# A change to a kernel

A Trainium2 kernel in raw Bass. Each change is traced through the code before it is run; then its result is given, and at the end why.

## The inputs

From the reference program:

~~~python
kernel_name = 'mk_hybrid_d1_jaxref_r4_6f4303'
~~~

The reference program's inputs, by name, type and shape:

~~~text
L0_attn_a_x: float32 [2, 2048, 256]
L0_attn_a_Wk: float32 [256, 256]
L0_attn_a_Wv: float32 [256, 256]
L0_attn_a_Wq: float32 [256, 256]
L0_attn_a_Wout: float32 [256, 256]
L0_attn_a_W0: float32 [256, 256]
L0_attn_a_W1: float32 [256, 256]
L0_attn_a_Wg_decay: float32 [1, 256]
L0_attn_a_bg_decay: float32 [1]
L0_attn_a_Wg_lr: float32 [1, 256]
L0_attn_a_bg_lr: float32 [1]
L0_attn_a_Wg_mom: float32 [1, 256]
L0_attn_a_bg_mom: float32 [1]
L0_attn_b_W_dq: float32 [256, 64]
L0_attn_b_W_uq: float32 [64, 256]
L0_attn_b_W_dkv: float32 [256, 64]
L0_attn_b_W_uk: float32 [64, 256]
L0_attn_b_W_uv: float32 [64, 256]
L0_attn_b_W_o: float32 [256, 256]
L0_ffn_gamma: float32 [256]
L0_ffn_beta: float32 [256]
L0_ffn_w_q: float32 [2048, 256]
L0_ffn_keys: float32 [8, 64, 2, 128]
L0_ffn_key_in: float32 [4096, 256]
L0_ffn_key_out: float32 [4096, 256]
~~~

## The kernel

This version passes the check below. Parts that the changes do not touch are left out, as marked.

~~~python
from contextlib import ExitStack
import concourse.bass as bass
from concourse import mybir
F32, F16, BF16 = mybir.dt.float32, mybir.dt.float16, mybir.dt.bfloat16
U16 = mybir.dt.uint16
ALU, ACT, AX = mybir.AluOpType, mybir.ActivationFunctionType, mybir.AxisListType
P = 128
D = 256
DH = D // P
BATCH, SEQ = 2, 2048
T = BATCH * SEQ
BLK = 512
BT = BLK // P
NBLK = T // BLK
# ... lines 15 to 17 left out
ONE = 1
# ... lines 19 to 29 left out
def newton_reciprocal(nc, chain, out, root, var_eps, tmp):
    chain.link(nc.vector.reciprocal(out, root))
# ... lines 32 to 37 left out
def layer_norm_pass(nc, sem, tag, x_dram, xt_dram, ident_dram, feature_stats=None, xln_dram=None,
                    prefetch=None, last_loads=None, last_root=None, last_statistics=None):
    with ExitStack() as ctx:
# ... lines 41 to 57 left out
        n_it = NBLK // LNB
# ... lines 59 to 68 left out
        def _(sp):
# ... lines 70 to 89 left out
            for u in range(LNB):
                sp.wait_ge(xln_ready, ONE + NBLK - LNB + u + 1)
                stores(NBLK - LNB + u, u)
# ... lines 93 to 97 left out
            for u in range(2):
                sp.wait_ge(xt_stored[u], ONE + 16 * NBLK // 2 * NK)
                if xln_dram is not None:
                    sp.wait_ge(xln_stored[u], ONE + 16 * NBLK // 2)
# ... lines 102 to 114 left out
        def _(act):
            def root(b, u):
                act.wait_ge(var_ready, ONE + b + 1)
                nc.scalar.activation(rstd[:, u, :], var_eps[:, u, :], ACT.Sqrt).then_inc(root_ready, 1)
# ... lines 119 to 124 left out
            with act.Fori(0, n_it) as i:
                root(i * LNB, 0)
                for u in range(LNB):
                    if u + 1 < LNB:
                        root(i * LNB + u + 1, u + 1)
# ... lines 130 to 133 left out
        def _(dve):
            def statistics(b, u, chain):
                for t in range(BT):
                    chain.mark(nc.vector.bn_stats(ln_stats[:, u, t, :], xin[u][:, t, :]))
                chain.wait()
                nc.vector.memset(gate[:, u:u + 1], 0.0)
                for t in range(BT):
                    chain.mark(nc.vector.bn_aggr(mv[:, u, t, :], ln_stats[:, u, t, :]))
                chain.wait()
                nc.vector.tensor_scalar_add(var_eps[:, u, :], mv[:, u, :, 1], LN_EPS).then_inc(var_ready, 1)
# ... lines 144 to 146 left out
            def normalise(b, u, k):
                two_before(dve, xt_ready, b, u)
                if xln_dram is not None:
                    dve.wait_ge(xln_stored[u % 2], ONE + k * 16)
                for t in range(BT):
                    last = nc.vector.tensor_scalar(xln[u % 2][:, t, :], xin[u][:, t, :], mv[:, u, t, 0:1], rstd[:, u, t:t + 1],
                                                   ALU.subtract, ALU.mult)
                last.then_inc(xln_ready, 1)
# ... lines 155 to 159 left out
            with dve.Fori(0, n_it) as i:
                chain = Chain(dve, steps, i * LN_LINKS)
                for u in range(LNB + 2):
                    b = i * LNB + u
                    if 1 <= u <= LNB:
                        deviations(b - 1, u - 1, chain)
                        normalise(b - 1, u - 1, i * (LNB // 2) + (u - 1) // 2)
                    if u < LNB:
# ... lines 168 to 170 left out
                        statistics(b, u, chain)
# ... lines 172 to 174 left out
            if last_statistics is not None:
                dve.wait_ge(counted, ONE + NBLK)
# ... lines 177 to 206 left out
def product_key_memory(nc, sem, tag, x_dram, y_dram, xt_dram, ident_dram, wct_dram, kin_dram, kout_dram, gamma, beta):
    with ExitStack() as ctx:
# ... lines 209 to 230 left out
        with ExitStack() as first:
            def fb(name, shape, dt=F32):
                return first.enter_context(nc.sbuf_tensor(tag + name, shape, dt))
            bn_st, bn_mv = fb("bn_st", [P, DH, NBLK, 6]), fb("bn_mv", [P, DH, 2])
# ... lines 235 to 265 left out
def routed_experts(nc, sem, tag, x_dram, y_dram, xt_dram, ident, xt_in, wct, kin_t, kout, scale, shift, consts_loaded,
                   xt_loaded, weights_loaded, kout_loaded, hidden):
    with ExitStack() as ctx:
# ... lines 269 to 471 left out
        def _(act):
            def normalise(c):
                act.wait_ge(xt_loaded, ONE + c * 16 + 16)
                above(act, sim_ready, 2 * c)
                for dh in range(DH):
                    last = nc.scalar.activation(xn[:, dh, :], xt_in[:, dh, :], ACT.Identity,
                                                bias=shift[:, dh:dh + 1], scale=scale[:, dh:dh + 1])
                last.then_inc(xn_ready, 1)
# ... lines 480 to 504 left out
            def one(c, slot):
                nxt = exists(c + 1)
                for s in range(NS):
# ... lines 508 to 511 left out
                    if s == XT_AT and exists(c + 2):
                        normalise(c + 2)
# ... lines 514 to 527 left out
            normalise(0)
# ... lines 529 to 531 left out
            for g in range(NG):
                gelu(0, 0, g)
                if g == NG // 2:
                    normalise(1)
# ... lines 536 to 1177 left out
def neural_memory(nc, sem, x_dram, y_dram, xln_dram, xt_dram, ident_dram, Wk, Wv, Wq, Wout, W0, W1, gate_w, gate_b, experts):
    with ExitStack() as ctx:
# ... lines 1180 to 1183 left out
        feature_stats = sb("feature_stats", (P, DH, NBLK, 6))
# ... lines 1185 to 1205 left out
def attention_project(nc, sem, x_dram, qk_dram, v_dram, ident_dram, W_dq, W_dkv, W_uq, W_uk, W_uv):
    with ExitStack() as ctx:
# ... lines 1208 to 1241 left out
        def _(sp):
# ... lines 1243 to 1247 left out
            for i, w in enumerate((W_dq, W_dkv)):
                sp.dma_start(down[:, :, i * DC:(i + 1) * DC], w.rearrange("(h p) c -> p h c", p=P)).then_inc(weights, 16)
            load(1)
            sp.wait_ge(up_zero, ONE + 3)
            sp.dma_start(up["q"][0:DC, :], W_uq).then_inc(weights, 16)
            sp.dma_start(up["k"][DC:P, :], W_uk).then_inc(weights, 16)
            sp.dma_start(up["v"][DC:P, :], W_uv).then_inc(weights, 16)
            load(2)
            for n in range(NCH):
                b, j, u = n // per, n % per, n % 2
                if u == 0 and n // 2 + XIN < NBLK:
                    load(n // 2 + XIN)
                sp.wait_ge(s["v_copied"], ONE + n + 1)
                groups = NU // BATCH
                dst = v_dram[b * groups:(b + 1) * groups, :, j * 2 * HG * VC:(j + 1) * 2 * HG * VC].rearrange("g p c -> p g c")
                sp.dma_start(dst, v[u][:].rearrange("p g t h c -> p g (t h c)")).then_inc(stored[u], 16)
                for k, name in enumerate("qk"):
                    sp.wait_ge(s["third_" + name], ONE + n + 1)
                    for h in range(DH):
                        dst = qk_dram[k, :, b * D + h * P:b * D + (h + 1) * P, j * CH:(j + 1) * CH].rearrange("a r t -> r a t")
                        sp.dma_start(dst, parts[name][u][:, :, h, :]).then_inc(stored[u], 16)
            for u in range(2):
                sp.wait_ge(stored[u], ONE + STORES * NCH // 2)
        @block.gpsimd
        def _(pool):
            for n in "qkv":
                nc.gpsimd.memset(up[n][:], 0.0).then_inc(up_zero, 1)
            for n in range(NCH):
                u = n % 2
                for name in "qk":
                    pool.wait_ge(s["second_" + name], ONE + n + 1)
                    nc.gpsimd.tensor_tensor(parts[name][u][:, 2, :, :], rest[name][u][:], parts[name][u][:, 1, :, :],
                                            ALU.subtract).then_inc(s["third_" + name], 1)
        @block.tensor
        def _(pe):
            def transpose(n):
                pe.wait_ge(s["xln_ready"], ONE + n // 2 + 1)
                above(pe, s["xt_copied"], n)
                for t in range(2):
                    for h in range(DH):
                        last = nc.tensor.transpose(p_xt[:, h, t * P:(t + 1) * P],
                                                   xln[n // 2 % 2][:, n % 2 * 2 + t, h * P:(h + 1) * P], ident[:])
                last.then_inc(s["xt_ready"], 1)
            def compress(n):
                pe.wait_ge(s["xt_copied"], ONE + n + 1)
                above(pe, s["c_copied"], n - 1)
                for h in range(DH):
                    last = nc.tensor.matmul(p_c[n % 2][:, 0:CH], down[:, h, :], xt[n % 2][:, h, :], start=h == 0, stop=h == DH - 1)
                last.then_inc(s["c_ready"], 1)
            pe.wait_ge(ident_loaded, ONE + 16)
            transpose(0)
            pe.wait_ge(weights, ONE + 80)
            compress(0)
            transpose(1)
            for n in range(NCH):
                u = n % 2
                if n + 2 < NCH:
                    transpose(n + 2)
                if n + 1 < NCH:
                    compress(n + 1)
                pe.wait_ge(s["c_copied"], ONE + n + 1)
                for name in "qk":
                    above(pe, s["rest_" + name], n - 1)
                    for h in range(DH):
                        last = nc.tensor.matmul(p_up[name][u][:, h, :], up[name][:, h * P:(h + 1) * P], ct[u][:], start=True, stop=True)
                    last.then_inc(s[name + "_ready"], 1)
                above(pe, s["v_copied"], n)
                for t in range(2):
                    last = nc.tensor.matmul(p_v[:, t, :], ct[u][:, t * P:(t + 1) * P], up["v"][:], start=True, stop=True)
                last.then_inc(s["v_ready"], 1)
        @block.scalar
        def _(act):
            def root(m):
                act.wait_ge(s["var_ready"], ONE + m + 1)
                nc.scalar.activation(rstd[m % 2][:], var_eps[m % 2][:], ACT.Sqrt).then_inc(s["root_ready"], 1)
            def copy_xt(n):
                act.wait_ge(s["xt_ready"], ONE + n + 1)
                above(act, s["c_ready"], n - 1)
                nc.scalar.copy(xt[n % 2][:], p_xt[:]).then_inc(s["xt_copied"], 1)
            def copy_compressed(n):
# ... lines 1328 to 1335 stand in the diff
            act.wait_ge(v_ones, ONE + 2)
            for n in range(NCH):
                u = n % 2
                if n + 2 < NCH:
                    copy_xt(n + 2)
                above(act, stored[u], n // 2 * STORES)
                for name in "qk":
                    act.wait_ge(s[name + "_ready"], ONE + n + 1)
                    nc.scalar.mul(parts[name][u][:, 0, :, :], p_up[name][u][:], scale[name]).then_inc(s["first_" + name], 1)
                if n + 1 < NCH:
                    copy_compressed(n + 1)
                act.wait_ge(s["v_ready"], ONE + n + 1)
                for t in range(2):
                    last = nc.scalar.copy(v[u][:, :, t, :, 0:DK], p_v[:, t, :].rearrange("p (g h c) -> p g h c", h=HG, c=DK))
                last.then_inc(s["v_copied"], 1)
# ... lines 1351 to 1358 stand in the diff
            def statistics(m):
                dve.wait_ge(x_loaded[m % XIN], ONE + (m // XIN + 1) * 16)
                above(dve, s["xln_ready"], m - 1)
                for t in range(BT):
                    chain.mark(nc.vector.bn_stats(ln_stats[m % 2][:, t, :], xin[m % XIN][:, t, :]))
                chain.wait()
                nc.vector.memset(gate[:], 0.0)
                for t in range(BT):
                    chain.mark(nc.vector.bn_aggr(mv[m % 2][:, t, :], ln_stats[m % 2][:, t, :]))
                chain.wait()
                nc.vector.tensor_scalar_add(var_eps[m % 2][:], mv[m % 2][:, :, 1], LN_EPS).then_inc(s["var_ready"], 1)
            def normalise(m):
                dve.wait_ge(s["root_ready"], ONE + m + 1)
                chain.link(newton_reciprocal(nc, chain, rstd[m % 2][:], rstd[m % 2][:], var_eps[m % 2][:], ln_tmp))
                above(dve, s["xt_ready"], 2 * (m - 1))
                for t in range(BT):
                    last = nc.vector.tensor_scalar(xln[m % 2][:, t, :], xin[m % XIN][:, t, :], mv[m % 2][:, t, 0:1],
                                                   rstd[m % 2][:, t:t + 1], ALU.subtract, ALU.mult)
                last.then_inc(s["xln_ready"], 1)
            for u in range(2):
                nc.vector.memset(v[u][:, :, :, :, DK:DK + 1].rearrange("p g t h c -> p (g t h) c"), 1.0).then_inc(v_ones, 1)
            statistics(0)
# ... lines 1381 to 1388 stand in the diff
                    nc.vector.scalar_tensor_tensor(rest[name][u][:], p_up[name][u][:], scale[name], parts[name][u][:, 0, :, :],
# ... lines 1390 to 1398 stand in the diff
    unit_weight = float(sum(weight)) / NU
    def block_pieces(n, qb):
        return [("max", n, h, qt, kb) for h in range(HG) for qt in range(STEP * qb, STEP * qb + STEP) for kb in range(qb + 1)]
    def cost(piece):
        kind, n, h, qt, kb = piece
        return piece_columns(qt, kb) + 120
    blocks = [(n, qb) for n in range(NU) for qb in range(QB)]
    starts = [steps.index((n, qb, 0)) for n, qb in blocks]
    ends = [s + STEP * qb + STEP - 1 for s, (n, qb) in zip(starts, blocks)]
    pieces = [p for b in blocks for p in block_pieces(*b)]
    unit_cost = float(sum(map(cost, pieces))) / NU
    last_of = {}
    for k, (_, n, h, qt, kb) in enumerate(pieces):
        last_of[n * QB + qt // STEP] = k
    AHEAD = 2
    first, one = last_of[AHEAD - 1] + 1, last_of[0] + 1
    prologue = pieces[:one] + [("r", 0)] + pieces[one:one + 3] + [("m", 0)] + pieces[one + 3:first]
    k, done, passed = first, sum(map(cost, pieces[:first])) / unit_cost, 0.0
    begin, turns, reduced, closed = done, [], [], list(range(1, AHEAD))
    for g in range(len(steps)):
        passed += weight[g] / unit_weight
        target = min(begin + CATCH_UP * passed, LEAD + passed)
        here = [("m", b) for b in reduced]
        front = [("r", b) for b in closed]
        reduced, closed = closed, []
        fresh = []
        while k < len(pieces) and done + cost(pieces[k]) / unit_cost / 2 < target:
            fresh.append(pieces[k])
            done += cost(pieces[k]) / unit_cost
            if k in last_of.values():
                closed.append(pieces[k][1] * QB + pieces[k][3] // STEP)
            k += 1
        turns.append(here + fresh[:1] + front + fresh[1:])
    assert k == len(pieces) and not closed and not reduced
    for b, e in enumerate(ends[:-1]):
        turns[e + 2].append(("o", b))
    for g, here in enumerate(turns):
        for turn in here:
            assert turn[0] != "m" or g + 3 <= starts[turn[1]], (g, turn)
    return steps, turns, starts, ends, prologue
def attention_units(nc, sem, qk_dram, v_dram, ao_dram, ident_dram):
    steps, turns, starts, ends, prologue = attention_plan()
    NST, SLOTS, ROWS = len(steps), 3, HG * STEP
    with ExitStack() as ctx:
        def sb(name, shape, dt=F32):
            return ctx.enter_context(nc.sbuf_tensor("at_" + name, shape, dt))
        def pb(name, shape):
            return ctx.enter_context(nc.psum_tensor("at_" + name, shape, F32))
        ident, identb = sb("ident", [P, P]), sb("identb", [P, P], BF16)
        mask_rows, mask_cols = sb("mask_rows", [P, P], BF16), sb("mask_cols", [P, P], BF16)
        q = [sb(f"q{i}", [P, HG, SEQ], BF16) for i in range(SLOTS)]
        k = [sb(f"k{i}", [P, HG, SEQ], BF16) for i in range(SLOTS)]
        v = [sb(f"v{i}", [P, QT, HG, VC]) for i in range(SLOTS)]
        prob = [sb(f"prob{i}", [P, HG, BLK]) for i in range(2)]
        part_max, row_max = [sb(f"part_max{i}", [P, ROWS, QB]) for i in range(QB)], sb("row_max", [P, P])
        m_rows, m_rest = sb("m_rows", [ROWS, M_ROWS, P], BF16), sb("m_rest", [ROWS, P])
        out_t, recip = sb("out_t", [P, BLK]), sb("recip", [P, STEP, HG])
        ao = [sb(f"ao{i}", [P, STEP, GD]) for i in range(2)]
        gate = sb("gate", [P, 1])
        p_s = [pb(f"p_s{i}", [P, 2, BLK]) for i in range(2)]
        p_o = pb("p_o", [P, BLK])
        p_ring = [pb(f"p_ring{i}", [P, BLK]) for i in range(RING)]
        names = ("ident_loaded", "made", "mask_zero", "turn_ready", "turn_taken", "row_max_ready", "m_steps", "m_ready",
                 "m_loaded", "s_ready", "prob_ready", "pv_done", "out_copied", "ao_steps", "ao_ready", "ones_set", "floor_set", "p_o_zero",
                 "row_zero")
        s = {n: sem("at_" + n) for n in names}
        loaded = [sem(f"at_loaded{i}") for i in range(SLOTS)]
        v_loaded = sem("at_v_loaded")
        first_loaded = [sem(f"at_first_loaded{i}") for i in range(QB)]
        stored = [sem(f"at_stored{i}") for i in range(2)]
        N_LOADS = 2 * len(PAIRS) + 1
        block = ctx.enter_context(nc.Block())
        def above(eng, what, value):
            if value > 0:
                eng.wait_ge(what, ONE + value)
        def unit_loaded(eng, n):
            eng.wait_ge(loaded[n % SLOTS], ONE + (n // SLOTS + (n % SLOTS != 0)) * 16 * N_LOADS)
        @block.gpsimd
        def _(pool):
            nc.gpsimd.memset(mask_rows[:], 0.0).then_inc(s["mask_zero"], 1)
# ... lines 1479 to 1655 left out
        def _(dve):
# ... lines 1657 to 1686 left out
            def normalise(b):
                nonlocal number
                dve.wait_ge(s["turn_ready"], ONE + number + 1)
                bank = p_ring[number % RING][:].rearrange("p (t h c) -> p t h c", t=STEP, h=HG)
                nc.vector.reciprocal(recip[:], bank[:, :, :, DK]).then_inc(s["ao_steps"], 1)
                above(dve, stored[b % 2], b // 2 * 16)
                dve.wait_ge(s["ao_steps"], ONE + b + 1)
                nc.vector.tensor_tensor(ao[b % 2][:].rearrange("p t (h c) -> p t h c", h=HG), bank[:, :, :, 0:DK],
                                        recip[:].unsqueeze(3).to_broadcast([P, STEP, HG, DK]), ALU.mult).then_inc(s["turn_taken"], 1)
                dve.wait_ge(s["turn_taken"], ONE + number + 1)
                nc.vector.memset(gate[:], 0.0).then_inc(s["ao_ready"], 1)
                number += 1
            def take_turns(of_step):
                for turn in of_step:
                    if turn[0] == "o":
                        normalise(turn[1])
# ... lines 1703 to 1719 left out
            normalise(len(ends) - 1)
# ... lines 1721 to 1746 left out
                sp.wait_ge(turned[u], ONE + i + 1)
                load_rows(u, b, j)
            def finish(u, i, last=False):
                sp.wait_ge(y_ready[u], ONE + i + 1)
                if not last:
                    load_x(u, i + 1)
                sp.dma_start(yout[:, bass.ds(i * 4 + u * 2, 2), :], y[u][:]).then_inc(y_stored[u], 16)
            def step(i, first, second):
                next_rows(1, i, *first)
                finish(0, i)
                next_rows(0, i + 1, *second)
                finish(1, i)
            for u in range(2):
                load_rows(u, 0, 0)
                load_x(u, 0)
            next_rows(0, 0, 0, 1)
            for b in range(BATCH):
                with sp.Fori(0, n_it - 2) as j:
                    step(b * n_it + j, (b, j + 1), (b, j + 2))
                if b + 1 < BATCH:
                    step(b * n_it + n_it - 2, (b, n_it - 1), (b + 1, 0))
                    step(b * n_it + n_it - 1, (b + 1, 0), (b + 1, 1))
            next_rows(1, BATCH * n_it - 2, BATCH - 1, n_it - 1)
            for i in (BATCH * n_it - 2, BATCH * n_it - 1):
                for u in range(2):
                    finish(u, i, last=i == BATCH * n_it - 1)
            for u in range(2):
                sp.wait_ge(y_stored[u], ONE + 16 * BATCH * n_it)
        @block.tensor
        def _(pe):
            def turn(u, i):
                pe.wait_ge(rows_loaded[u], ONE + i * 32 + 32)
                pe.wait_ge(copied[u], ONE + i)
                for h in range(DH):
                    for t in range(2):
                        last = nc.tensor.transpose(p_t[u][:, h, t * P:(t + 1) * P],
                                                   rows[u][:, t, :, :].rearrange("p g c -> p (g c)")[:, h * P:(h + 1) * P], ident[:])
                last.then_inc(turned[u], 1)
            def product(u, i):
                pe.wait_ge(copied[u], ONE + i + 1)
                pe.wait_ge(y_ready[u], ONE + i)
                for t in range(2):
                    for h in range(DH):
                        last = nc.tensor.matmul(p_y[u][:, t, :], rows_t[u][:, h, t * P:(t + 1) * P], wo[:, h, :],
                                                start=h == 0, stop=h == DH - 1)
                last.then_inc(summed[u], 1)
            pe.wait_ge(consts, ONE + 32)
            turn(0, 0)
            with pe.Fori(0, BATCH * n_it - 1) as i:
                turn(1, i)
                product(0, i)
                turn(0, i + 1)
                product(1, i)
            turn(1, BATCH * n_it - 1)
            product(0, BATCH * n_it - 1)
            product(1, BATCH * n_it - 1)
        @block.scalar
        def _(act):
            with act.Fori(0, BATCH * n_it) as i:
                for u in range(2):
                    act.wait_ge(turned[u], ONE + i + 1)
                    act.wait_ge(summed[u], ONE + i)
                    nc.scalar.copy(rows_t[u][:], p_t[u][:]).then_inc(copied[u], 1)
        @block.vector
        def _(dve):
            with dve.Fori(0, BATCH * n_it) as i:
                for u in range(2):
                    dve.wait_ge(summed[u], ONE + i + 1)
                    dve.wait_ge(x_loaded[u], ONE + i * 16 + 16)
                    dve.wait_ge(y_stored[u], ONE + i * 16)
                    nc.vector.tensor_tensor(y[u][:], p_y[u][:], x[u][:], ALU.add).then_inc(y_ready[u], 1)
def attention(nc, sem, x_dram, y_dram, qk_dram, v_dram, ao_dram, ident_dram, W_dq, W_uq, W_dkv, W_uk, W_uv, W_o):
    with ExitStack() as ctx:
        attention_project(nc, sem, x_dram, qk_dram, v_dram, ident_dram, W_dq, W_dkv, W_uq, W_uk, W_uv)
        attention_units(nc, sem, qk_dram, v_dram, ao_dram, ident_dram)
        attention_output(nc, sem, x_dram, y_dram, ao_dram, ident_dram, W_o)
class StageSemaphores:
    def __init__(self, nc):
        self.nc, self.sems = nc, []
    def __enter__(self):
# ... lines 1827 to 1833 stand in the diff
            self.nc.all_engine_barrier()
            self.nc.clear_and_free_semaphores(self.sems)
            self.nc.all_engine_barrier()
def hybrid_block(nc, a, out):
    def scratch(name, shape, dt=F32):
        return nc.dram_tensor(name, shape, dt, kind="Internal").ap()
    x = a["L0_attn_a_x"].rearrange("b s d -> (b s) d")
    y = out.rearrange("b s d -> (b s) d")
    x1, x2, x3, xln = (scratch(n, (T, D)) for n in ("x1", "x2", "x3", "xln"))
    xt = scratch("xt", (NCH, P, DH, CH))
    ident = scratch("ident", (P, P))
    wct, kin = scratch("wct", (P, DH, NSUB)), scratch("kin_t", (P, 2, DH, NE), F16)
    kout = scratch("kout_parts", (P, 2, NX, D), F16)
    qk = scratch("qk", (2, 3, BATCH * D, SEQ), BF16)
    v = scratch("v", (NU, P, QT * HG * VC))
    ao = scratch("attn_rows", (NU, SEQ, GD))
    def m(name):
        return a["L0_attn_a_" + name]
    def b(name):
        return a["L0_attn_b_" + name]
    def f(name):
        return a["L0_ffn_" + name]
    with StageSemaphores(nc) as sem:
        identity_prepare(nc, sem, ident)
    with StageSemaphores(nc) as sem:
        neural_memory(nc, sem, x, x1, xln, xt, ident, m("Wk"), m("Wv"), m("Wq"), m("Wout"), m("W0"), m("W1"),
                      [m("Wg_decay"), m("Wg_lr"), m("Wg_mom")], [m("bg_decay"), m("bg_lr"), m("bg_mom")],
                      (f("w_q"), f("keys"), f("key_in"), f("key_out"), wct, kin, kout))
    with StageSemaphores(nc) as sem:
        product_key_memory(nc, sem, "f1_", x1, x2, xt, ident, wct, kin, kout, f("gamma"), f("beta"))
    with StageSemaphores(nc) as sem:
        attention(nc, sem, x2, x3, qk, v, ao, ident, b("W_dq"), b("W_uq"), b("W_dkv"), b("W_uk"), b("W_uv"), b("W_o"))
    with StageSemaphores(nc) as sem:
        product_key_memory(nc, sem, "f2_", x3, y, xt, ident, wct, kin, kout, f("gamma"), f("beta"))
def kernel(**inputs):
    import numpy as _np
    import concourse.bacc as _bacc
    from concourse import mybir as _mybir
    from concourse.bass_utils import run_bass_kernel_spmd as _run
    nc = _bacc.Bacc("TRN2", target_bir_lowering=False, num_devices=1)
    arrays, aps = {}, {}
    for name, value in inputs.items():
        a = _np.ascontiguousarray(value)
        arrays[f"in_{name}"] = a
        aps[name] = nc.dram_tensor(f"in_{name}", a.shape, _mybir.dt.from_np(a.dtype), kind="ExternalInput").ap()
    out = nc.dram_tensor("out", (BATCH, SEQ, D), F32, kind="ExternalOutput").ap()
    hybrid_block(nc, aps, out)
    r = _run(nc, [arrays], core_ids=[0])
    return r.results[0]["out"]
~~~

## The check

Each version is built for the chip and then run in the instruction-level simulator with its race detector on. The run must end, and the outputs must be finite and agree with the reference within bounds. A version can fail by a data race, a semaphore race, a deadlock, NaN or inf, wrong values, a read of memory that it has not written, or a refusal by the build. The simulator fills memory that was never written with NaN and refuses most reads of bytes that still belong to an earlier tile.

## Change 1, to the kernel above

~~~diff
--- before.py
+++ after.py
@@ -1328,8 +1328,8 @@
                 act.wait_ge(s["c_ready"], ONE + n + 1)
                 above(act, s["v_ready"], n - 1)
                 nc.scalar.copy(ct[n % 2][:], p_c[n % 2][:, 0:CH]).then_inc(s["c_copied"], 1)
-            root(0)
-            root(1)
+            for m in range(3):
+                root(m)
             copy_xt(0)
             copy_xt(1)
             copy_compressed(0)
@@ -1351,8 +1351,8 @@
                 for name in "qk":
                     act.wait_ge(s["rest_" + name], ONE + n + 1)
                     nc.scalar.copy(parts[name][u][:, 1, :, :], rest[name][u][:]).then_inc(s["second_" + name], 1)
-                if u == 0 and n // 2 + 2 < NBLK:
-                    root(n // 2 + 2)
+                if u == 1 and n // 2 + 3 < NBLK:
+                    root(n // 2 + 3)
         @block.vector
         def _(dve):
             chain = Chain(dve, s["ln_steps"])
@@ -1381,8 +1381,9 @@
             normalise(0)
             statistics(1)
             normalise(1)
+            statistics(2)
             for n in range(NCH):
-                u, ahead = n % 2, n // 2 + 2
+                u, ahead = n % 2, n // 2 + 2 + n % 2
                 for name in "qk":
                     dve.wait_ge(s["first_" + name], ONE + n + 1)
                     above(dve, s["third_" + name], n - 1)
@@ -1390,9 +1391,9 @@
                                                    ALU.mult, ALU.subtract).then_inc(s["rest_" + name], 1)
                 if ahead < NBLK:
                     if u == 0:
+                        normalise(ahead)
+                    else:
                         statistics(ahead)
-                    else:
-                        normalise(ahead)
 def attention_plan():
     steps = [(n, qb, kt) for n in range(NU) for qb in range(QB) for kt in range(STEP * qb + STEP)]
     weight = [2 * 2 * (BLK - P * max(0, kt - STEP * qb)) + 400 for n, qb, kt in steps]
@@ -1827,7 +1828,8 @@
         return self.sem
     def sem(self, name):
         self.sems.append(self.nc.alloc_semaphore(name=name))
-        self.nc.sync.sem_inc(self.sems[-1], ONE)
+        engines = (self.nc.gpsimd, self.nc.scalar, self.nc.vector, self.nc.tensor)
+        engines[len(self.sems) % len(engines)].sem_inc(self.sems[-1], ONE)
         return self.sems[-1]
     def __exit__(self, kind, value, trace):
         if kind is None:
~~~

### Trace

1. Hunks in order.
 - ACT prologue: `root(0)`, `root(1)` become roots 0, 1 and 2. Touches `var_ready`, `root_ready`, `var_eps[m % 2]`, `rstd[m % 2]`.
 - ACT loop: `root(n // 2 + 2)` at even n becomes `root(n // 2 + 3)` at odd n.
 - DVE prologue: adds `statistics(2)` after `normalise(1)`. Touches `xin[2 % XIN]`, `ln_stats[0]`, `mv[0]`, `var_eps[0]`, `gate`.
 - DVE loop: `ahead = n // 2 + 2 + n % 2`.
 - DVE loop: even trips normalise, odd trips gather statistics.
 - `StageSemaphores.sem`: the starting +ONE moves from sync to gpsimd, scalar, vector or tensor, chosen by `len(self.sems) % 4`. This touches every semaphore of every stage.

2. Coverage of blocks. BLK is 512, T is 4096, NBLK is 8. Transposes use `n // 2` as the block, so NCH is 16 (CH 256).
 DVE before the loop: S0 N0 S1 N1 S2. Trip 0: ahead 2, N2. Trip 1: ahead 0+2+1=3, S3. Trip 2: ahead 3, N3. Trip 3: S4. Trip 9: 4+2+1=7, S7. Trip 10: 5+2=7, N7. Trip 11: 5+2+1=8, nothing. Trips 12 to 15: nothing.
 ACT roots: 0, 1, 2, then n=1 gives 3, n=3 gives 4, n=9 gives 7, n=11 gives 8 and is skipped. Each block gets one S, one root and one N, in ascending order, so the counts in `var_ready`, `root_ready` and `xln_ready` keep their meaning.

3. Does the third root in the ACT prologue starve anything DVE needs? `root(2)` waits `var_ready` at ONE+3, which S2 supplies. S2 follows N1, and N1 waits `root_ready` at ONE+2, supplied by `root(1)`, which is earlier on ACT. `above(dve, s["xt_ready"], 2 * (m - 1))` is -2 for N0 and 0 for N1, so neither waits for PE. S2 waits `above(..., 1)` on `xln_ready`, given by N0.
 S2 also needs block 2 in SBUF. `load(2)` stands behind `sp.wait_ge(up_zero, ONE + 3)`, which the Pool memsets supply without waiting for ACT. `load(2)` comes before the store loop, whose first load is `n // 2 + XIN`; with `load(0)` among the omitted lines this fits XIN of 3. The load's own wait is left out. No printed cycle passes through `copy_xt(0)`.

4. Can N2 at DVE trip 0 wait on something that needs it? It waits `root_ready` ONE+3 (ACT prologue) and `xt_ready` ONE+2, meaning transposes 0 and 1. PE issues both before its loop. `transpose(1)` needs `xt_copied` ONE+1, from `copy_xt(0)` after the roots.
 General case: N(m) runs at trip 2m-4 and waits for transposes through 2m-3. PE trip 2m-5 issues transpose 2m-3, before the products of trip 2m-4. For m=5: DVE trip 6, transposes through 7, issued in PE trip 5.
 In the other direction, `transpose(4)` at PE trip 2 needs `xln_ready` ONE+3, N2 at DVE trip 0. That is earlier than before.

5. Is statistics, now one trip earlier, ahead of its load? S3 at DVE trip 1 needs `load(3)`, issued in SP trip 0 before that trip's store waits. S4 at trip 3 needs `load(4)`, issued at SP trip 2, once SP trip 1 has met `v_copied` and `third_*` at ONE+2. Those come from ACT trip 1 and Pool trip 1; Pool needs `second_*` of trip 1, which ACT copies before `root(3)`.
 S7 at trip 9 needs `load(7)` at SP trip 8, behind SP trip 7. S(m) is at 2m-5 and the load is behind trip 2m-7, so two trips of slack remain. ACT's `root(m)` ends trip 2m-5 and needs only S(m), whose DVE trip needs `first_*` of that same trip, already issued. No cycle.

6. Do the two-deep buffers survive? S2 overwrites `mv[0]` and `var_eps[0]`. Its wait, `above(dve, s["xln_ready"], m - 1)`, is ONE+1: N0's final `tensor_scalar`, the last reader of `mv[0]` and `rstd[0]`, has completed. `root(0)` read `var_eps[0]` before `root_ready`, on which N0 waited.
 `root(2)` writes `rstd[0]` only after `var_ready` ONE+3, hence after S2 and so after N0. Middle case: S5 waits ONE+4, N3 complete, and `root(5)` follows it. Last: S7 waits ONE+6, N5 complete. N(m) writes `xln[m % 2]` after both transposes of block m-2.

7. Same-engine hazards on DVE. The Trainium skill's VectorE page warns that a read after write between DVE instructions is not safe without a semaphore. The order S0 N0 S1 N1 S2 N2 S3 is exactly the former alternation; only the `scalar_tensor_tensor` pairs moved between its members. Inside S, `chain.wait()` separates `bn_stats`, `bn_aggr` and the add. `normalise` uses `chain.link`. The new adjacency N1 to S2 has the form of N0 to S1. The inside of `Chain` is left out. `rest` and `parts` share no bytes with the statistics tiles.

8. Initial increments: could a wait ever block for want of one? Each engine issues its `sem_inc` at allocation, ahead of its block body. None stands behind a wait of the same block, so all starting units arrive. `wait_ge(copied[u], ONE + i)` at i=0 is met by the initial unit alone.

9. Could an initial +1, now unordered with DMA increments issued by sync, let a wait pass early? The missing unit can only lower the value. `weights` at ONE+80: five DMAs give 80, one short without the unit. `ident_loaded` at 17: one DMA gives 16. `x_loaded[0]` at 17 could be met without the unit only by two loads, and the second reuses the slot after the first is consumed.
 For compute semaphores, N0 and N1 can raise `xln_ready` to 2 without the starting unit, meeting PE's first wait at 2; N0 is still complete. The old sync increment was likewise on a different queue from DVE, so this form is not new. For DMA semaphores the former same-queue order is lost. Whether the block entry orders the queues is not printed, so a detector complaint stays a residual risk.

10. Is the clear ordered with the scattered increments? `__exit__` has `all_engine_barrier`, clear, `all_engine_barrier`; all four issuing engines take part, and the next stage allocates afterwards. Inside `attention`, three functions allocate within one stage but free nothing between them, so no semaphore is reused. A semaphore increment is legal on each engine's sequencer.

11. Weighing. Block coverage, buffer reuse and cross-engine progress close on printed waits, apart from the load's own wait, which is left out. The riskiest new access is S2's overwrite of `mv[0]` and `var_eps[0]` before the loop, closed by `above(dve, s["xln_ready"], m - 1)`. The remaining doubt is a semaphore race between the moved starting units and DMA increments; the thresholds stay conservative there. The forecast is a pass.

Verdict before the run: it passes the check (chance of passing: 79 in 100).

### Result

The version failed with a semaphore race.

~~~text
SemaphoreRace: DVE (I-20720) increments semaphore 106:ap_xln_ready from 2 to 3 and is not ordered after SP (I-19836)'s wait for it >= 2, which can be met by PE (I-19799) (incremented it to 1) and also by this update: on hardware the wait may pass after either.
~~~

## Trying a fix

DVE's 2 to 3 is `normalise(1)`; SP's wait for 2 likely belongs to `load(3)`, awaiting `normalise(0)`. PE's 0 to 1 is the starting unit, moved off sync by `engines[...].sem_inc`. The wait counts that unit and `normalise(0)`. `normalise(1)` follows the latter, but neither the unit nor the wait: the two normalisations alone could reach 2. Step 9 saw this form but called it old. Formerly the unit preceded SP's loads in queue order, and `statistics` waits on `x_loaded`, so DVE's counts followed it. A repair must put the unit before those loads again. Waiting on sync for each scattered unit would race with unordered first increments such as the `up_zero` memsets. The allocator serves every stage, so restoring sync there mends every semaphore.

~~~diff
--- before.py
+++ after.py
@@ -1829,6 +1829,5 @@
     def sem(self, name):
         self.sems.append(self.nc.alloc_semaphore(name=name))
-        engines = (self.nc.gpsimd, self.nc.scalar, self.nc.vector, self.nc.tensor)
-        engines[len(self.sems) % len(engines)].sem_inc(self.sems[-1], ONE)
+        self.nc.sync.sem_inc(self.sems[-1], ONE)
         return self.sems[-1]
     def __exit__(self, kind, value, trace):
~~~

With the unit on sync, it precedes SP's loads and, through `x_loaded`, both normalisations; `normalise(1)` then follows everything SP's wait counted. The earlier statistics and roots stay. `statistics(2)` still waits for `normalise(0)`, and `root(3)` for `statistics(3)`, whose load SP issues in trip 0. Counts and space are unchanged. A hidden fault could lie only in the left-out `load` or `Chain`; the DVE order S, N, S, N is kept, so the risk is small. Chance of passing: 93 in 100.

The patched version passed the check.

The run confirms that the starting units on sync close the race with the lookahead kept; the patched version was not run on a chip. It cures the fault by restoring an order, and gives up the spreading of units over four engines. "would race with unordered first increments such as the `up_zero` memsets" is unproven: a unit issued on gpsimd would precede those memsets, and which engine issued the unit of `up_zero` is not printed. "A repair must put the unit before those loads again" is too strong: a unit of `xln_ready` issued on DVE would precede both normalisations in program order, so `normalise(1)` would follow all that SP's wait counted; this was not run. XIN of 3 and SP's waiting line were guesses, since the lines that set XIN and the body of `load` are left out.

## Why change 1 failed

For a wait for at least a count, an uncounted increment is safe when ordered after the wait or after the increments that the wait counted. This rule is settled from the checking tools' source. Before the change, sync's queue order and the wait on `x_loaded` in `statistics` put DVE's increments behind the unit.

On a chip (not run) this race looks harmless by arithmetic. A late unit only lowers the count, so a wait passes later than intended, never earlier. With the unit missing, value 2 means both blocks are normalised.

The trace in hindsight. Step 9 went wrong. It found the very substitution, "N0 and N1 can raise `xln_ready` to 2 without the starting unit", then dismissed it because N0 is complete. That answers whether data is harmed, whereas the check also fails a version for a semaphore race.

Its support, "The old sync increment was likewise on a different queue from DVE, so this form is not new", looked at queues and not at the order that the `x_loaded` wait carries from SP to DVE.

Step 9 also picked PE's wait. Since PE issues this unit itself, PE's own wait follows it in program order; the exposed waiter is SP. The residual doubt was placed on DMA semaphores, though the race lay on a compute semaphore, between PE's starting unit and a DVE increment. Step 11 repeated that misplacement and took conservative thresholds as a pass. Steps 5 and 6 decide the reordered blocks, and they hold: the patched version keeps that order and passes.

To carry over. When an initial semaphore increment moves to another engine, check for each semaphore and each wait that does not itself follow the initial increment that every later, uncounted increment is ordered after that wait, or after all the increments it counted, the initial one included. A threshold that cannot pass too early still fails this check if a later increment can stand in for the initial one.
